# A change to a kernel

A Trainium2 kernel in raw Bass. Each change is traced through the code before it is run; then its result is given, and at the end why.

## The inputs

From the reference program:

~~~python
kernel_name = 'mk_cond_seq_d4_seqx_r4_a5e1bf'
~~~

The reference program's inputs, by name, type and shape:

~~~text
x: float32 [8, 512, 256]
cond_256: float32 [8, 64]
L0_cond_norm_w: float32 [256, 64]
L0_cond_up_w: float32 [2048, 256]
L0_cond_down_w: float32 [256, 1024]
L1_cond_Wd: float32 [128, 256]
L1_cond_bd: float32 [128]
L1_cond_Wu: float32 [256, 128]
L1_cond_bu: float32 [256]
L1_cond_Wdd: float32 [32768, 64]
L1_cond_bdd: float32 [32768]
L1_cond_Wdu: float32 [32768, 64]
L1_cond_bdu: float32 [32768]
L2_cond_attn_gamma_w: float32 [256, 64]
L2_cond_attn_beta_w: float32 [256, 64]
L2_cond_W_q: float32 [256, 256]
L2_cond_W_k: float32 [256, 256]
L2_cond_W_v: float32 [256, 256]
L2_cond_W_o: float32 [256, 256]
L2_cond_attn_alpha_w: float32 [256, 64]
L2_cond_ffn_gamma_w: float32 [256, 64]
L2_cond_ffn_beta_w: float32 [256, 64]
L2_cond_gate_w: float32 [1024, 256]
L2_cond_hidden_w: float32 [1024, 256]
L2_cond_out_w: float32 [256, 1024]
L2_cond_out_b: float32 [256]
L2_cond_ffn_alpha_w: float32 [256, 64]
L3_cond_weight: float32 [256]
L3_cond_bias: float32 [256]
L3_cond_lin_w: float32 [256, 64]
L3_cond_lin_b: float32 [256]
~~~

## The kernel

This version passes the check below. Parts that the changes do not touch are left out, as marked.

~~~python
from contextlib import ExitStack
import concourse.bass as bass
from concourse import mybir
F32 = mybir.dt.float32
F32R = mybir.dt.float32r
BF16 = mybir.dt.bfloat16
ACT = mybir.ActivationFunctionType
ALU = mybir.AluOpType
AX = mybir.AxisListType.X
P = 128
NB, L, D = 8, 512, 256
KD = D // P
C = 64
FF = 1024
KF = FF // P
BN = 128
NH, DH = 16, 16
GH = 4
# ... lines 19 to 31 stand in the diff
ROUNDS = 2
(C_NORM, C_GA, C_BA, C_AA, C_GF, C_BF, C_AF, C_LIN) = range(8)
(V_BD, V_BU, V_OB, V_W, V_B, V_LB) = range(6)
# ... lines 35 to 37 left out
def build(nc, x, xT, condT, cond_w, vec, up_wT, down_wT, gen_w, gen_base, gen_bias,
          wqT, wkT, wvT, woT, gate_wT, hid_wT, out_wT, outT):
    ctx = ExitStack()
    with ctx:
        names = [0]
        def sb(c, name, shape, dt=F32):
            names[0] += 1
            return c.enter_context(nc.sbuf_tensor(f"{name}_{names[0]}", shape, dt))
# ... lines 46 to 60 left out
        shared = sb(ctx, "shared", [P, NB * KT * D])
        b_wload = sem(ctx, "b_weights_loaded")
        c_wload = [sem(ctx, f"c_weights{n}_loaded") for n in range(3)]
        def load_attention_weights(eng):
            for n, w in enumerate((wqT, wkT, woT, wvT)):
                eng.dma_start(shared[:, n * KD * D:(n + 1) * KD * D].rearrange("p (k n) -> p k n", k=KD),
                              w.rearrange("(k p) n -> p k n", p=P)).then_inc(b_wload, 16)
        def load_ffn_weights(eng):
# ... lines 69 to 76 stand in the diff
                        gen_w, gen_base, gen_bias, xres, gen, cv, vecs, c3, w2, afob, mean_w, eps6, eps5,
                        shared, load_attention_weights, gen_dram)
        attention(nc, ExitStack(), sb, pb, sem, xres, gen, cv, vecs, mean_w, eps6,
                  qo_dram, ko_dram, den_dram, shared, b_wload, load_ffn_weights)
        feed_forward(nc, ExitStack(), sb, pb, sem, xres, gen, cv, c3, w2, afob, mean_w, eps5, outT,
                     shared, c_wload)
def quantised_block(nc, ctx, sb, pb, sem, x, xT, condT, cond_w, vec, up_wT, down_wT,
                    gen_w, gen_base, gen_bias, xres, gen, cv, vecs, c3, w2, afob, mean_w, eps6, eps5,
                    shared, load_next_weights, gen_dram):
    with ctx:
        xtok = shared[:].rearrange("p (b t d) -> p b t d", b=NB, t=KT)
# ... lines 88 to 103 left out
        base = sb(ctx, "base", [P, 512])
# ... lines 105 to 107 left out
        ident = sb(ctx, "ident", [P, P])
        ident_b = sb(ctx, "ident_b", [P, P], BF16)
# ... lines 110 to 129 left out
        S = {n: sem(ctx, "a_" + n) for n in (
            "up0_loaded up1_loaded up2_loaded up3_loaded down_loaded norm_loaded small_loaded cond_zeroed cond_loaded xT0_loaded xT1_loaded x0_loaded xT_loaded x_loaded "
            "chunk0_loaded chunk1_loaded base_loaded consts ident up_hi up_lo down_abs wsum wq_chain down_q "
# ... lines 133 to 147 left out
        def _(sp):
# ... lines 149 to 160 left out
            sp.dma_start(base[:], gen_base).then_inc(S["base_loaded"], 16)
# ... lines 162 to 171 left out
            for chunks, rows in ((NCHUNK - 1, slice(0, P - CROWS)), (NCHUNK, slice(P - CROWS, P))):
                for r in range(ROUNDS):
                    sp.wait_ge(S[f"gen{r}_stored"], 64 * chunks)
                for half in range(2):
                    sp.dma_start(gen[rows, :, half * 256:(half + 1) * 256],
                                 gen_dram[half, :, rows, :].rearrange("b p n -> p b n")).then_inc(S["gen_loaded"], 16)
# ... lines 178 to 181 left out
        def _(pool):
# ... lines 183 to 187 left out
            nc.gpsimd.memset(ident[:], 0.0).then_inc(S["ident"], 1)
            nc.gpsimd.memset(ident_b[:], 0.0).then_inc(S["ident"], 1)
            pool.wait_ge(S["ident"], 2)
            for m in (ident, ident_b):
                nc.gpsimd.affine_select(out=m[:], in_=m[:], compare_op=ALU.not_equal, fill=1.0, base=0,
                                        pattern=[[-1, P]], channel_multiplier=1).then_inc(S["ident"], 1)
        @block.scalar
        def _(act):
# ... lines 196 to 247 left out
            def store_round(cc, r):
# ... lines 249 to 253 left out
                for ct in range(4):
                    row = CROWS * cc + 2 * (4 * r + ct)
# ... lines 256 to 296 left out
        def _(dve):
            def scaled_x(b):
# ... lines 299 to 306 left out
                for k in range(KD):
                    ins = nc.vector.tensor_scalar(
# ... lines 309 to 350 left out
            def later_constants():
                dve.wait_ge(S["base_loaded"], 32)
                nc.vector.scalar_tensor_tensor(out=base[:], in0=bias[:], scalar=0.1, in1=base[:],
                                               op0=ALU.mult, op1=ALU.add).then_inc(S["basev"], 1)
# ... lines 355 to 357 left out
                for k in range(KD):
                    nc.vector.tensor_scalar(c3[:, k], tb[:, k], vecs[:, V_B, k:k + 1], vecs[:, V_W, k:k + 1],
                                            ALU.add, ALU.mult).then_inc(S["c3"], 1)
# ... lines 361 to 364 left out
            def residual(n, b, t):
# ... lines 366 to 368 left out
                nc.vector.scalar_tensor_tensor(
                    out=x1[:], in0=y_ps[:, 0:D], scalar=deq[:, t:t + 1],
                    in1=xtok[:, bass.ds(b, 1), t].rearrange("p a d -> p (a d)"),
                    op0=ALU.mult, op1=ALU.add).then_inc(S["x1"], 1)
            for i, first, last in batches(dve):
                for c in range(2):
                    for t in range(KT):
# ... lines 376 to 395 left out
                        nc.vector.tensor_scalar(asc[:], arc[:], 127.0, None, ALU.mult).then_inc(S["qchain"], 1)
# ... lines 397 to 408 left out
                        if first and u == 3:
                            dve.wait_ge(S["r0sq"], 2)
                            nc.vector.reciprocal(r0[:, KT:NT], rms[:, KT:NT]).then_inc(S["r0"], 1)
# ... lines 412 to 415 left out
            def generated(b):
                if b == 0:
                    dve.wait_ge(S["gen_loaded"], 64)
                nc.vector.scalar_tensor_tensor(out=gen[:, b], in0=gen[:, b], scalar=0.1, in1=base[:],
                                               op0=ALU.mult, op1=ALU.add).then_inc(S["gend"], 1)
# ... lines 421 to 427 left out
        def _(pe):
            def cond_products(m0, m1):
                for m in range(m0, m1):
                    for k in range(KD):
                        o = (m * KD + k) * NB
                        ins = nc.tensor.matmul(gen_ps[:, o:o + NB], condw[:, m, k * P:(k + 1) * P],
                                               cond_diag[0:C, 0, :], start=True, stop=True)
                ins.then_inc(S["cond_ps"], 1)
# ... lines 436 to 448 left out
            def up(ps, col, par, t, split=None):
                for half in range(2):
                    if split is not None:
                        pe.wait_ge(S["up_lo"], split + half)
# ... lines 453 to 455 left out
                    for s, (k, a, w) in enumerate(steps):
                        ins = nc.tensor.matmul(ps[:, half * 512:(half + 1) * 512],
# ... lines 458 to 460 left out
            def down(n):
# ... lines 462 to 464 left out
                for k in range(KF):
                    ins = nc.tensor.matmul(y_ps[:, 0:D], qT[:, k], dq[:, k], start=k == 0, stop=k == KF - 1)
                ins.then_inc(S["down"], 1)
            def transpose_q(n):
# ... lines 469 to 471 left out
                for k in range(KF):
                    ins = nc.tensor.transpose(qT_ps[:, k], q[:, k * P:(k + 1) * P], ident_b[:])
                ins.then_inc(S["qT_ps"], 1)
            def transpose_x1(n):
# ... lines 476 to 478 left out
                for k in range(KD):
                    ins = nc.tensor.transpose(x1T_ps[:, k, 0:P], x1[:, k * P:(k + 1) * P], ident[:])
                ins.then_inc(S["x1T_ps"], 1)
            def generate(cc, r, c):
                if r == 0:
                    pe.wait_ge(S[f"chunk{c}_loaded"], 16 * (cc // 2 + 1) if isinstance(cc, int) else 8 * (cc - c) + 16)
                if isinstance(cc, int) and cc == 0 and r == 0:
# ... lines 486 to 488 left out
                for ct in range(4):
                    ins = nc.tensor.matmul(gen_ps[32 * ct:32 * ct + 2 * NB, :],
                                           cond_diag[:].rearrange("p a b -> p (a b)"), chunk[c][:, 4 * r + ct],
                                           start=True, stop=True)
                ins.then_inc(S["gen_ps"], 1)
            for i, first, last in batches(pe):
                for c in range(2):
                    for t in range(KT):
# ... lines 497 to 503 left out
                        if first and u == 0:
                            pe.wait_ge(S["ident"], 4)
# ... lines 506 to 526 left out
def attention(nc, ctx, sb, pb, sem, xres, gen, cv, vecs, mean_w, eps6,
              qo_dram, ko_dram, den_dram, shared, wload, load_next_weights):
    with ctx:
# ... lines 530 to 532 left out
        g_hi = sb(ctx, "g_hi", [P, 512], F32R)
        g_lo = sb(ctx, "g_lo", [P, 512], F32R)
        hf = sb(ctx, "hf", [P, KD, L])
# ... lines 536 to 558 stand in the diff
        misc = pb(ctx, "misc_ps", [P, L])
# ... lines 560 to 566 stand in the diff
        ring = [sem(ctx, f"b_ring{g}_loaded") for g in range(NG)]
        mrow = [sem(ctx, f"b_mrow{g}_loaded") for g in range(NG)]
        block = ctx.enter_context(nc.Block())
# ... lines 570 to 578 stand in the diff
        def wait(eng, name, count):
            if not (isinstance(count, int) and count <= 0):
                eng.wait_ge(S[name], count)
        def wait_apart(eng, name, count, held):
            if isinstance(count, int):
                return wait(eng, name, count)
            value = eng.to_reg(count)
            eng.wait_ge(*held)
            eng.wait_ge(S[name], value)
        def one(ap, i):
            return ap[:, bass.ds(i, 1)]
        def qk_bank(j, m):
            return st_ps[m // 2][:, m % 2] if isinstance(j, int) and j == 0 else misc[:]
# ... lines 592 to 595 left out
        def head_of(j, i):
            return (j - 1, i + LEAD) if i + LEAD < NH else (j, i + LEAD - NH)
        def has_max(i, has_p, has_b):
            return has_b if i + LEAD < NH else has_p
        def split_group(i):
            h = (i + LEAD) % NH
            return h // GH if h % GH == GH - 1 else None
        def normalise_heads(engine, eng, f):
            wait(eng, "rcp", f + 1)
            for par in range(2):
                eng.wait_ge(S[f"opk{par}_in"], 128 * (f + 1))
            engine.tensor_tensor(opk[:], opk[:], hf[:], ALU.mult).then_inc(S["on"], 1)
        def low_heads(engine, eng, f):
            wait(eng, "on_hi", f + 1)
            engine.tensor_tensor(m_lo[:], opk[:], m_hi[:].bitcast(F32), ALU.subtract).then_inc(S["on_lo"], 1)
# ... lines 611 to 640 stand in the diff
                    wait(sp, "on_lo", b)
                sp.dma_start(den_dram[bass.ds(b, 1), GH * g:GH * (g + 1), :].rearrange("a h q -> (a h) q"),
                             oaug[g % 2][DH:DH + 97:32, :]).then_inc(S[f"oden{g % 2}_out"], 16)
                for a in range(GH):
                    h = GH * g + a
                    sp.dma_start(opk[(h % 8) * DH:(h % 8 + 1) * DH, h // 8, :], oaug[g % 2][32 * a:32 * a + DH, :]) \
                        .then_inc(S[f"opk{g % 2}_in"], 16)
            def spread_sums(f, p):
                if p is not None:
                    wait_apart(sp, "v_ps", 2 * (p + 1), (S["raw_lo"], 3))
                    sp.wait_ge(S["raw_lo"], 3)
                for half in range(2):
                    wait_apart(sp, f"oden{half}_out", 16 * NG // 2 * (f + 1), (S["raw_lo"], 3))
                    sp.wait_ge(S["raw_lo"], 3)
                for k in range(KD):
                    src = den_dram[bass.ds(f, 1), 8 * k:8 * k + 8, :].rearrange("a h q -> (a h) q")
                    sp.dma_start(hf[:, k], src.unsqueeze(1).broadcast_to([8, DH, L])).then_inc(S["den_in"], 16)
            for j, has_a, has_p, has_b, has_f in iterations(sp):
                b, p, f = j - 1, j, j - 2
                for i in range(NH):
                    if i == 0 and has_b:
# ... lines 662 to 664 left out
                    if i in (2, 6, 10) and has_b:
                        store_max(b, (i + 2) // 4)
                    if 2 <= i < 6 and has_p:
# ... lines 668 to 670 left out
                    if i == 7 and has_p:
                        load_ring(p, 0)
                    if i == 7 and has_f:
                        spread_sums(f, p if has_p else None)
                    if i == 7 and has_p:
                        load_ring(p, 1)
                    if i == 10 and has_b:
                        store_heads(b, 0)
                    if i == 11 and has_p:
                        load_ring(p, 2)
                    if i == 11 and has_b:
                        store_heads(b, 1)
                    if i == 14 and has_p:
                        store_max(p, 0)
                if isinstance(j, int) and j == NB + 1:
                    sp.wait_ge(S["av_step"], 4 * (NG * NB - 1))
# ... lines 687 to 695 stand in the diff
            for j, has_a, has_p, has_b, has_f in iterations(pool):
                a, p, b, f = j + 1, j, j - 1, j - 2
                for i in range(NH):
# ... lines 699 to 713 stand in the diff
                        wait(pool, "g_hi", a + 1)
                        sub(g_lo[:], one(gen, a).rearrange("p a n -> p (a n)"), g_hi[:].bitcast(F32)) \
                            .then_inc(S["g_lo"], 1)
                    if i == 5 and has_a:
                        wait(pool, "x1_hi", a + 1)
# ... lines 719 to 725 stand in the diff
                        low_heads(nc.gpsimd, pool, f)
        @block.scalar
        def _(act):
# ... lines 729 to 736 left out
            def copy(out, in_):
                return nc.scalar.activation(out, in_, ACT.Copy)
            def evac_heads(b, g):
                wait(act, "av_step", 4 * (NG * b + g + 1))
                wait(act, f"opk{g % 2}_in", 64 * (2 * b + g // 2))
                wait(act, f"oden{g % 2}_out", 16 * (2 * b + g // 2))
                copy(oaug[g % 2][:], av_ps[:]).then_inc(S["oaug"], 1)
            def evac_max(G, b, g):
                wait(act, "mt_ps", G + 1)
                if isinstance(G, int) and G == 0:
# ... lines 747 to 754 stand in the diff
            def root(out, count, ln_name, name):
                wait_apart(act, ln_name, count, (S["raw_hi"], 3))
                nc.scalar.activation(out, out, ACT.Exp, scale=-0.5).then_inc(S[name], 1)
            for j, has_a, has_p, has_b, has_f in iterations(act):
                a, p, b, f = j + 1, j, j - 1, j - 2
                for i in range(NH):
                    if i == 0 and has_p:
                        for k in range(KD):
                            wait(act, "t", KD * p + k + 1)
                            nc.scalar.activation(hf[:, k], hf[:, k], ACT.Identity,
                                                 bias=cv[:, C_BA, k, bass.ds(p, 1)]).then_inc(S["h"], 1)
# ... lines 766 to 771 stand in the diff
                        wait(act, "qk_ps", 4 * a)
                        copy(m_hi[:], x_all(a)).then_inc(S["x1_hi"], 1)
                    if i in (6, 7) and has_p:
                        u = i - 6
                        wait(act, "v_ps", 2 * p + u + 1)
                        wait(act, "vaug", KT * p)
                        copy(vtmp[:, 2 * u:2 * u + 2].rearrange("p t n -> p (t n)"), misc[:]).then_inc(S["vtmp"], 1)
                    if i == 8 and has_a:
                        wait(act, "l1d_ps", a + 1)
# ... lines 781 to 787 stand in the diff
                    if i == 14 and has_a:
                        log_mean(rn[:], misc[:], "suma_ps", a + 1, "lna")
                    if i == 15 and has_f:
                        log_mean(one(gen, f).rearrange("p a n -> p (a n)"), misc[:], "sumf_ps", f + 1, "lnf")
                        root(one(gen, f).rearrange("p a n -> p (a n)"), f + 1, "lnf", "rf")
                    if has_b:
                        h = NH * b + i
                        g = i // GH
                        if i % GH == 0:
                            wait(act, "av_step", 4 * (NG * b + g - 1))
# ... lines 798 to 806 stand in the diff
                                                 ACT.Exp, scale=float(DH) ** -0.5).then_inc(S["exp"], 1)
                    if i == 8 and has_f:
                        wait_apart(act, "den_in", 32 * (f + 1), (S["raw_hi"], 3))
# ... lines 810 to 812 left out
                    if i == 0 and has_p:
                        wait(act, "h", KD * (p + 1))
                        copy(m_hi[:], hf[:]).then_inc(S["h_hi"], 1)
                    if i == 1 and has_a:
                        wait(act, "l1u_ps", 2 * a)
# ... lines 818 to 828 stand in the diff
                        wait_apart(act, "x2", KD * (a + 1), (S["raw_hi"], 3))
                        nc.scalar.activation(hf[:], x_all(a), ACT.Square).then_inc(S["sqa"], 1)
                    if i == 13 and has_f:
# ... lines 832 to 837 left out
                    if i in (7, 11, 15) and has_b:
                        evac_heads(b, i // 4 - 1)
        @block.vector
        def _(dve):
            raw = shared
            nc.vector.memset(av_ps[:], 0.0).then_inc(S["av_zeroed"], 1)
            for n, w in enumerate("qko"):
                wait(dve, "raw_hi", n + 1)
# ... lines 846 to 865 stand in the diff
                    def take_maxima(tiles):
                        if has_max(i, has_p, has_b):
# ... lines 868 to 874 stand in the diff
                    if i == 1 and has_p:
                        wait(dve, "h_hi", p + 1)
                        nc.vector.tensor_tensor(m_lo[:, 1], hf[:, 1], m_hi[:, 1].bitcast(F32), ALU.subtract) \
                            .then_inc(S["h_lo1"], 1)
# ... lines 879 to 886 stand in the diff
                        nc.vector.scalar_tensor_tensor(out=x_of(a, k), in0=misc[:],
                                                       scalar=vecs[:, V_BU, k:k + 1], in1=x_of(a, k),
                                                       op0=ALU.add, op1=ALU.add).then_inc(S["x2"], 1)
                    if i in (12, 13) and has_f:
                        k = i - 12
                        wait(dve, "op_ps", KD * f + k + 1)
                        nc.vector.scalar_tensor_tensor(out=x_of(f, k), in0=misc[:],
                                                       scalar=cv[:, C_AA, k, bass.ds(f, 1)], in1=x_of(f, k),
                                                       op0=ALU.mult, op1=ALU.add).then_inc(S["x3"], 1)
                    if i == 14 and has_f:
                        wait(dve, "sqf", f + 1)
                        if has_a:
                            wait(dve, "suma_ps", a + 1)
                        nc.vector.tensor_tensor(tmp[:], hf[:, 0], hf[:, 1], ALU.add).then_inc(S["addF"], 1)
# ... lines 901 to 907 stand in the diff
                    if i == 12 and has_a:
                        wait(dve, "sqa", a + 1)
                        nc.vector.tensor_tensor(tmp[:], hf[:, 0], hf[:, 1], ALU.add).then_inc(S["addA"], 1)
                    if i == NH - 1 and has_a:
# ... lines 912 to 914 left out
                        for k in range(KD):
                            nc.vector.scalar_tensor_tensor(out=hf[:, k], in0=x_of(a, k),
                                                           scalar=cv[:, C_GA, k, bass.ds(a, 1)], in1=rn[:],
                                                           op0=ALU.mult, op1=ALU.mult).then_inc(S["t"], 1)
        @block.tensor
        def _(pe):
            free = []
            def take_misc(name_after, count_after):
                for use in free:
                    wait(pe, *use)
                free[:] = [(name_after, count_after)]
            def product(out, stat, mov, ks):
                steps = [(k, s, m) for k in ks for s, m in hi_lo_passes(stat, mov)]
                for n, (k, s, m) in enumerate(steps):
                    ins = nc.tensor.matmul(out, s(k), m(k), start=n == 0, stop=n == len(steps) - 1)
                return ins
            def cut(t, c0, n):
                return lambda k: t[:, k, c0:c0 + n]
# ... lines 933 to 948 stand in the diff
            wait(pe, "raw_lo", 3)
            pe.wait_ge(S["wv"], 1)
# ... lines 951 to 969 stand in the diff
                        kt = i % GH
                        G = NG * vb + vg
                        if kt == 0:
                            wait(pe, "exp", 2 * GH * (G + 1))
                            wait(pe, "oaug", G)
                        if vg == 0:
                            wait(pe, "vaug", KT * vb + kt + 1)
                        for c in range(GH):
                            ins = nc.tensor.matmul(av_ps[32 * c:32 * c + DH + 1, :], vaug[:, kt, GH * vg + c, :],
# ... lines 979 to 1008 stand in the diff
                        o = (m % 2) * P
                        product(qk_bank(j, m), (cut(w_hi[n], o, P), cut(w_lo[n], o, P)), moving, range(KD)) \
                            .then_inc(S["qk_ps"], 1)
                    if i in (5, 6) and has_p:
                        take_misc("vtmp", 2 * p + i - 5 + 1)
                        for t in range(2):
                            kt = 2 * (i - 5) + t
                            for k in range(KD):
                                ins = nc.tensor.matmul(misc[:, t * D:(t + 1) * D], hf[:, k, kt * P:(kt + 1) * P],
                                                       wv[:, k], start=k == 0, stop=k == KD - 1)
                        ins.then_inc(S["v_ps"], 1)
                    if i == 7 and has_a:
                        take_misc("dn_f", a + 1)
                        wait(pe, "x1_lo", a + 1)
                        wait(pe, "g_lo", a + 1)
                        product(misc[:], (lambda k: g_hi[:, k * P:(k + 1) * P], lambda k: g_lo[:, k * P:(k + 1) * P]),
                                moving, range(KD)).then_inc(S["l1d_ps"], 1)
                    if i in (9, 10) and has_a:
                        k0 = i - 9
                        take_misc("x2", KD * a + k0 + 1)
# ... lines 1029 to 1035 stand in the diff
                        wait(pe, "on_lo", f + 1)
                        product(misc[:], (cut(w_hi["o"], k0 * P, P), cut(w_lo["o"], k0 * P, P)), moving, range(KD)) \
                            .then_inc(S["op_ps"], 1)
                    if i == 13 and has_a:
                        take_misc("lna", a + 1)
                        wait(pe, "addA", a + 1)
                        nc.tensor.matmul(misc[:], mean_w[:], tmp[:], start=True, stop=True).then_inc(S["suma_ps"], 1)
                    if i == 14 and has_f:
                        take_misc("lnf", f + 1)
                        wait(pe, "addF", f + 1)
                        nc.tensor.matmul(misc[:], mean_w[:], tmp[:], start=True, stop=True).then_inc(S["sumf_ps"], 1)
def feed_forward(nc, ctx, sb, pb, sem, xres, gen, cv, c3, w2, afob, mean_w, eps5, outT,
                 shared, wload):
    with ctx:
# ... lines 1050 to 1055 left out
        h_hi = sb(ctx, "hh_hi", [P, NB, KD, L], F32R)
        h_lo = sb(ctx, "hh_lo", [P, NB, KD, L], F32R)
# ... lines 1058 to 1074 left out
        S = {n: sem(ctx, "c_" + n) for n in (
            "w_hi w_lo t h gate_done silu hid_done pf p_hi p_lo out_step "
            "y x4 xsum mean d sq sqsum var ln rstd e fin stored").split()}
        block = ctx.enter_context(nc.Block())
        def batches(eng):
            yield 0, True, False
            with eng.Fori(1, NB - 1) as b:
# ... lines 1082 to 1084 left out
        def wait(eng, name, count):
            if not (isinstance(count, int) and count <= 0):
                eng.wait_ge(S[name], count)
        def x_of(b, k):
            return xres[:, bass.ds(b, 1), k].rearrange("p a t -> p (a t)")
        def x_all(b):
            return xres[:, bass.ds(b, 1)].rearrange("p a k t -> p (a k) t")
        def part(tensor, b, k):
            return tensor[:, bass.ds(b, 1), k].rearrange("p a t -> p (a t)")
        pieces = [(n, half) for half in range(2) for n in range(3)]
        def piece(n, half):
            hi, lo = ((gate_hi, gate_lo), (hid_hi, hid_lo), (out_hi, out_lo))[n]
            src = raw[n].rearrange("p (k n) -> p k n", k=hi.shape[1])
# ... lines 1098 to 1109 left out
        def _(act):
            for n, half in pieces:
                src, hi, _ = piece(n, half)
                act.wait_ge(wload[n], 16)
                nc.scalar.activation(hi, src, ACT.Copy).then_inc(S["w_hi"], 1)
            for b, makes, ends in batches(act):
                for f in range(KF):
# ... lines 1117 to 1121 left out
                    if f == 0 and ends:
                        wait(act, "out_step", n)
                        for k in range(KD):
                            nc.scalar.activation(y[:, k], out_ps[:, k], ACT.Identity,
                                                 scale=cv[:, C_AF, k, bass.ds(b - 1, 1)],
                                                 bias=afob[:, k, bass.ds(b - 1, 1)]).then_inc(S["y"], 1)
# ... lines 1128 to 1139 left out
                    if f == 7 and ends:
                        for k in range(KD):
                            wait(act, "e", KD * (b - 1) + k + 1)
                            nc.scalar.activation(x_of(b - 1, k), d[:, k], ACT.Identity, scale=w2[:, k:k + 1],
                                                 bias=c3[:, k, bass.ds(b - 1, 1)]).then_inc(S["fin"], 1)
        @block.vector
        def _(dve):
            def split_weights(n):
                src, hi, lo = piece(*pieces[n])
# ... lines 1149 to 1151 left out
            def normalise(b, stages=(0, 1, 2)):
                if 0 in stages:
                    for k in range(KD):
                        nc.vector.scalar_tensor_tensor(out=t[:, k], in0=x_of(b, k),
                                                       scalar=cv[:, C_GF, k, bass.ds(b, 1)],
                                                       in1=gen[:, bass.ds(b, 1)].rearrange("p a n -> p (a n)"),
                                                       op0=ALU.mult, op1=ALU.mult).then_inc(S["t"], 1)
# ... lines 1159 to 1163 left out
                if 2 in stages:
                    for k in range(KD):
                        wait(dve, "h", 2 * KD * b + k + 1)
                        nc.vector.scalar_tensor_tensor(out=part(h_lo, b, k), in0=t[:, k],
                                                       scalar=cv[:, C_BF, k, bass.ds(b, 1)],
                                                       in1=part(h_hi, b, k).bitcast(F32),
                                                       op0=ALU.add, op1=ALU.subtract).then_inc(S["h"], 1)
# ... lines 1171 to 1173 left out
            for b, makes, ends in batches(dve):
                for f in range(KF):
# ... lines 1176 to 1190 left out
                    if f == 6 and ends:
                        wait(dve, "rstd", b)
                        for k in range(KD):
                            nc.vector.tensor_tensor(d[:, k], d[:, k], rstd, ALU.mult).then_inc(S["e"], 1)
# ... lines 1195 to 1207 left out
        def _(pe):
            def product(out, stat, mov, ks, first=True, last=True):
                steps = [(k, s, m) for k in ks for s, m in hi_lo_passes(stat, mov)]
                for n, (k, s, m) in enumerate(steps):
                    ins = nc.tensor.matmul(out, s(k), m(k), start=first and n == 0, stop=last and n == len(steps) - 1)
                return ins
            for b, makes, ends in batches(pe):
                moving = (lambda k: part(h_hi, b, k), lambda k: part(h_lo, b, k))
                for f in range(KF):
# ... lines 1217 to 1232 left out
                    if makes and f or ends and not f:
# ... lines 1234 to 1239 left out
                        for k in range(KD):
                            ins = product(out_ps[:, k], (lambda _: out_hi[:, g, k * P:(k + 1) * P],
# ... lines 1242 to 1288 left out
~~~

## The check

Each version is built for the chip and then run in the instruction-level simulator with its race detector on. The run must end, and the outputs must be finite and agree with the reference within bounds. A version can fail by a data race, a semaphore race, a deadlock, NaN or inf, wrong values, a read of memory that it has not written, or a refusal by the build. The simulator fills memory that was never written with NaN and refuses most reads of bytes that still belong to an earlier tile.

## Change 1, to the kernel above

~~~diff
--- before.py
+++ after.py
@@ -19,13 +19,13 @@
 NG = NH // GH
 KT = L // P
 NT = NB * KT
-SLOTS = 6
+SLOTS = 3
 QROWS = SLOTS * DH
-SROWS = QROWS + 3
-Q_PART = (0, 0, 0, 1, 1, 2)
-K_PART = (0, 1, 2, 0, 1, 0)
-STORES = 3
-LEAD = 6
+MPARTS = 2
+SROWS = QROWS + MPARTS
+HALF = P // 2
+STORES = 2
+LEAD = 7
 MAGIC = 12582912.0
 NCHUNK = NB
 CROWS = P // NCHUNK
@@ -69,8 +69,8 @@
             for n, w in enumerate((gate_wT, hid_wT, out_wT)):
                 eng.dma_start(shared[:, n * KD * FF:(n + 1) * KD * FF].rearrange("p (k n) -> p k n", n=w.shape[1]),
                               w.rearrange("(k p) n -> p k n", p=P)).then_inc(c_wload[n], 16)
-        qo_dram = nc.dram_tensor("q_parts", [NB, NH, QROWS, L], BF16, kind="Internal").ap()
-        ko_dram = nc.dram_tensor("k_parts", [NB, NH, QROWS, L], BF16, kind="Internal").ap()
+        qo_dram = nc.dram_tensor("q_parts", [NB, NH, QROWS, L], F32, kind="Internal").ap()
+        ko_dram = nc.dram_tensor("k_parts", [NB, NH, QROWS, L], F32, kind="Internal").ap()
         gen_dram = nc.dram_tensor("generated", [2, NB, P, 256], F32, kind="Internal").ap()
         den_dram = nc.dram_tensor("denominators", [NB, NH, L], F32, kind="Internal").ap()
         quantised_block(nc, ExitStack(), sb, pb, sem, x, xT, condT, cond_w, vec, up_wT, down_wT,
@@ -536,23 +536,21 @@
         m_hi = sb(ctx, "m_hi", [P, KD, L], F32R)
         m_lo = sb(ctx, "m_lo", [P, KD, L], F32R)
         rn = sb(ctx, "rn", [P, L])
-        dn_hi = sb(ctx, "dn_hi", [P, L], F32R)
-        dn_lo = sb(ctx, "dn_lo", [P, L], F32R)
         tmp = sb(ctx, "tmp", [P, L])
-        stage = [sb(ctx, f"stage{i}", [P, 3, L], BF16) for i in range(2)]
-        qring = sb(ctx, "qring", [P, NG, GH, L], BF16)
-        kring = sb(ctx, "kring", [P, NG, GH, L], BF16)
+        stage = [sb(ctx, f"stage{i}", [P, 2, L], F32R) for i in range(2)]
+        dn_hi, dn_lo = stage[0][:, 0], stage[0][:, 1]
+        qring = sb(ctx, "qring", [P, NG, GH // 2, L], F32R)
+        kring = sb(ctx, "kring", [P, NG, GH // 2, L], F32R)
         pbuf = [shared[:].rearrange("p (a k t) -> p a k t", a=GH, k=KT),
                 sb(ctx, "pbuf1", [P, GH, KT, L])[:]]
         vtmp = sb(ctx, "vtmp", [P, KT, D])
         vaug = sb(ctx, "vaug", [P, KT, NH, DH + 1])
         oaug = [sb(ctx, f"oaug{i}", [P, L]) for i in range(2)]
         opk = sb(ctx, "opk", [P, KD, L])
-        mx = sb(ctx, "mx", [P, KT, GH])
-        mr = sb(ctx, "mr", [P, KT, GH])
-        mparts = sb(ctx, "mparts", [P, KT, 3, GH], BF16)
-        mT = sb(ctx, "mT", [3 * GH, L], BF16)
-        ident_b = sb(ctx, "identb", [P, P], BF16)
+        mx = [sb(ctx, f"mx{i}", [P, KT, GH]) for i in range(2)]
+        mparts = sb(ctx, "mparts", [P, KT, MPARTS, GH], F32R)
+        mT = sb(ctx, "mT", [MPARTS * GH, L], F32R)
+        ident = sb(ctx, "ident", [P, P])
         st_ps = [pb(ctx, f"st_ps{i}", [P, 2, L]) for i in range(2)]
         mx_ps = [pb(ctx, f"mx_ps{i}", [P, L]) for i in range(2)]
         av_ps = pb(ctx, "av_ps", [P, L])
@@ -560,7 +558,7 @@
         S = {n: sem(ctx, "b_" + n) for n in (
             "wv av_zeroed raw_hi raw_lo setup identity "
             "x1_hi x1_lo g_hi g_lo l1d_ps dn_f dn_hi dn_lo l1u_ps x2 sqa addA suma_ps lna rn "
-            "t h h_hi h_lo h_lo1 qk_ps qk_hi r1 qk_mid qk_lo qk0_out qk1_out v_ps vtmp vaug "
+            "t h h_hi h_lo h_lo1 qk_ps qk_hi qk_lo qk0_out qk1_out v_ps vtmp vaug "
             "mx_ready mx_free msplit mchain mt_ps mT "
             "st_ready exp av_step oaug oden0_out oden1_out opk0_in opk1_in den_in lnd rcp on on_hi on_lo op_ps x3 "
             "sqf addF sumf_ps lnf rf").split()}
@@ -570,9 +568,9 @@
         def iterations(eng):
             def flags(j):
                 return (j, 0 <= j + 1 < NB, 0 <= j < NB, 0 <= j - 1 < NB, 0 <= j - 2 < NB)
-            for j in (-1, 0, 1):
+            for j in (-1, 0, 1, 2):
                 yield flags(j)
-            with eng.Fori(2, NB - 1) as j:
+            with eng.Fori(3, NB - 1) as j:
                 yield (j, True, True, True, True)
             for j in (NB - 1, NB, NB + 1):
                 yield flags(j)
@@ -611,30 +609,33 @@
         @block.sync
         def _(sp):
             def load_ring(b, g):
-                if not (isinstance(b, int) and b == 0):
+                if isinstance(b, int) and b == 0:
+                    sp.wait_ge(S["setup"], 2)
+                else:
                     wait_apart(sp, "st_ready", 2 * (NH * (b - 1) + GH * (g + 1)), (S["raw_lo"], 3))
                 for par in range(2):
                     sp.wait_ge(S[f"qk{par}_out"], 16 * 2 * STORES * (b + 1))
                 for dram, dst in ((qo_dram, qring), (ko_dram, kring)):
-                    sp.dma_start(dst[0:QROWS, g], dram[bass.ds(b, 1), g * GH:(g + 1) * GH, :, :]
-                                 .rearrange("a h r q -> (a r) h q")).then_inc(ring[g], 16)
+                    heads = dram[bass.ds(b, 1), g * GH:(g + 1) * GH, :, :].rearrange(
+                        "a (c s) r q -> s (a r) c q", s=2)
+                    for s in range(2):
+                        sp.dma_start(dst[s * HALF:s * HALF + QROWS, g].bitcast(F32), heads[s]).then_inc(ring[g], 16)
             def store_max(b, g):
                 wait(sp, "mT", NG * b + g + 1)
-                for part in range(3):
-                    sp.dma_start(qring[QROWS + part:QROWS + part + 1, g], mT[part * GH:(part + 1) * GH, :]) \
-                        .then_inc(mrow[g], 16)
+                for part in range(MPARTS):
+                    for s in range(2):
+                        row, src = s * HALF + QROWS + part, part * GH + s * GH // 2
+                        sp.dma_start(qring[row:row + 1, g].bitcast(F32),
+                                     mT[src:src + GH // 2, :].bitcast(F32)).then_inc(mrow[g], 16)
             def store_parts(p, m):
-                wait(sp, "qk_mid", 4 * p + m + 1)
                 wait(sp, "qk_lo", 4 * p + m + 1)
                 dram = (qo_dram, ko_dram)[m // 2]
                 rows = dram[bass.ds(p, 1), (m % 2) * 8:(m % 2) * 8 + 8, :, :].rearrange(
                     "a h (d s) q -> (a h d) s q", s=SLOTS)
-                for s0, n in ((0, 3), (3, 2), (5, 1)):
-                    if m // 2:
-                        src = stage[m % 2][:, 0:n, :]
-                    else:
-                        src = stage[m % 2][:, Q_PART[s0]:Q_PART[s0] + 1, :].broadcast_to([P, n, L])
-                    sp.dma_start(rows[:, s0:s0 + n, :], src).then_inc(S[f"qk{m % 2}_out"], 16)
+                hi, lo = stage[m % 2][:, 0:1, :], stage[m % 2][:, 1:2, :]
+                pair = stage[m % 2][:, 0:2, :] if m // 2 else hi.broadcast_to([P, 2, L])
+                for slots, src in ((slice(0, 2), pair), (slice(2, 3), hi if m // 2 else lo)):
+                    sp.dma_start(rows[:, slots, :], src.bitcast(F32)).then_inc(S[f"qk{m % 2}_out"], 16)
             def store_heads(b, g):
                 wait(sp, "oaug", NG * b + g + 1)
                 if g == 0:
@@ -687,9 +688,9 @@
                     load_next_weights(sp)
         @block.gpsimd
         def _(pool):
-            nc.gpsimd.memset(ident_b[:], 0.0).then_inc(S["identity"], 1)
+            nc.gpsimd.memset(ident[:], 0.0).then_inc(S["identity"], 1)
             pool.wait_ge(S["identity"], 1)
-            nc.gpsimd.affine_select(out=ident_b[:], in_=ident_b[:], compare_op=ALU.not_equal, fill=1.0, base=0,
+            nc.gpsimd.affine_select(out=ident[:], in_=ident[:], compare_op=ALU.not_equal, fill=1.0, base=0,
                                     pattern=[[-1, P]], channel_multiplier=1).then_inc(S["identity"], 1)
             def sub(out, a, b):
                 return nc.gpsimd.tensor_tensor(out, a, b, ALU.subtract)
@@ -699,15 +700,11 @@
                     if i == 0 and has_p:
                         wait(pool, "h_hi", p + 1)
                         sub(m_lo[:, 0], hf[:, 0], m_hi[:, 0].bitcast(F32)).then_inc(S["h_lo"], 1)
-                    if 2 <= i < 6 and has_p:
-                        m = i - 2
-                        wait(pool, "qk_mid", 4 * p + m + 1)
-                        sub(stage[m % 2][:, 2], tmp[:], stage[m % 2][:, 1]).then_inc(S["qk_lo"], 1)
                     if isinstance(j, int) and j == 1 and i == 0:
-                        pool.wait_ge(S["setup"], 2)
+                        pool.wait_ge(S["setup"], 3)
                     if i < KT and has_b:
                         wait(pool, "vtmp", 2 * b + i // 2 + 1)
-                        wait_apart(pool, "av_step", 4 * (NG * b - 1) + i + 1, (S["setup"], 2))
+                        wait_apart(pool, "av_step", 4 * (NG * b - 1) + i + 1, (S["setup"], 3))
                         nc.gpsimd.tensor_copy(vaug[:, i, :, 0:DH], vtmp[:, i].rearrange("p (h d) -> p h d", d=DH)) \
                             .then_inc(S["vaug"], 1)
                     if i == 1 and has_a:
@@ -719,7 +716,7 @@
                         sub(m_lo[:], x_all(a), m_hi[:].bitcast(F32)).then_inc(S["x1_lo"], 1)
                     if i == 8 and has_a:
                         wait(pool, "dn_hi", a + 1)
-                        sub(dn_lo[:], tmp[:], dn_hi[:].bitcast(F32)).then_inc(S["dn_lo"], 1)
+                        sub(dn_lo, tmp[:], dn_hi.bitcast(F32)).then_inc(S["dn_lo"], 1)
                     if i == 9 and has_f and has_b:
                         normalise_heads(nc.gpsimd, pool, f)
                     if i == 10 and has_f and has_b:
@@ -747,8 +744,8 @@
                     pass
                 else:
                     pb_, pg = (b, g - 1) if g else (b - 1, NG - 1)
-                    act.wait_ge(mrow[pg], 48 * (pb_ + 1))
-                copy(mT[:], misc[0:3 * GH, 0:L // 2].bitcast(BF16)).then_inc(S["mT"], 1)
+                    act.wait_ge(mrow[pg], 32 * MPARTS * (pb_ + 1))
+                copy(mT[:], misc[0:MPARTS * GH, :]).then_inc(S["mT"], 1)
             def log_mean(out, ps, ready, count, name):
                 wait(act, ready, count)
                 nc.scalar.activation(out, ps, ACT.Ln, bias=eps6[:]).then_inc(S[name], 1)
@@ -766,6 +763,8 @@
                     if 2 <= i < 6 and has_p:
                         m = i - 2
                         wait(act, "qk_ps", 4 * p + m + 1)
+                        if m == 0:
+                            wait(act, "l1u_ps", KD * (p + 1))
                         wait(act, f"qk{m % 2}_out", 16 * STORES * (2 * p + m // 2))
                         copy(stage[m % 2][:, 0], qk_bank(j, m)).then_inc(S["qk_hi"], 1)
                     if i == 5 and has_a:
@@ -781,7 +780,9 @@
                         nc.scalar.activation(tmp[:], misc[:], ACT.Relu, bias=vecs[:, V_BD, 0:1]) \
                             .then_inc(S["dn_f"], 1)
                         wait(act, "dn_f", a + 1)
-                        copy(dn_hi[:], tmp[:]).then_inc(S["dn_hi"], 1)
+                        if has_p:
+                            wait(act, "qk0_out", 16 * STORES * 2 * (p + 1))
+                        copy(dn_hi, tmp[:]).then_inc(S["dn_hi"], 1)
                     if i == 10 and has_f:
                         wait(act, "on", f + 1)
                         copy(m_hi[:], opk[:]).then_inc(S["on_hi"], 1)
@@ -798,9 +799,9 @@
                         if isinstance(b, int) and b == 0 and i == 0:
                             wait(act, "raw_lo", 3)
                         for half in range(2):
-                            if half == 1 and i in (2, 6, 10):
-                                evac_max(NG * b + (i + 2) // 4, b, (i + 2) // 4)
-                            if half == 1 and i == 14 and has_p:
+                            if half == 1 and i in (1, 5, 9):
+                                evac_max(NG * b + (i + 3) // 4, b, (i + 3) // 4)
+                            if half == 1 and i == 13 and has_p:
                                 evac_max(NG * p, p, 0)
                             wait(act, "st_ready", 2 * h + half + 1)
                             nc.scalar.activation(pbuf[g % 2][:, i % GH, 2 * half:2 * half + 2], st_ps[half][:],
@@ -818,11 +819,8 @@
                         copy(g_hi[:], one(gen, a).rearrange("p a n -> p (a n)")).then_inc(S["g_hi"], 1)
                     if i == 14 and has_a:
                         root(rn[:], a + 1, "lna", "rn")
-                    if i == 14 and has_p and not has_b:
+                    if i == 13 and has_p and not has_b:
                         evac_max(NG * p, p, 0)
-                    if 2 <= i < 6 and has_p:
-                        wait(act, "r1", 4 * p + i - 2 + 1)
-                        copy(stage[i % 2][:, 1], tmp[:]).then_inc(S["qk_mid"], 1)
                     if i == 11 and has_a:
                         if has_f:
                             wait(act, "on", f + 1)
@@ -846,20 +844,17 @@
                 nc.vector.tensor_tensor(w_lo[w][:].rearrange("p k n -> p (k n)"), raw[:, n * 512:(n + 1) * 512],
                                         w_hi[w][:].rearrange("p k n -> p (k n)").bitcast(F32),
                                         ALU.subtract).then_inc(S["raw_lo"], 1)
-            nc.vector.memset(kring[QROWS:P], 1.0).then_inc(S["setup"], 1)
+            for s in range(2):
+                nc.vector.memset(kring[s * HALF + 32:(s + 1) * HALF].bitcast(F32), 1.0).then_inc(S["setup"], 1)
             nc.vector.memset(vaug[:], 1.0).then_inc(S["setup"], 1)
-            def split_max(G):
+            def split_max(G, g):
                 wait(dve, "mt_ps", G)
                 wait(dve, "mx_free", 16 * (G + 1))
-                m3 = [mparts[:, :, n] for n in range(3)]
-                nc.vector.tensor_scalar(m3[0], mx[:], -1.0, None, ALU.mult).then_inc(S["mchain"], 1)
-                dve.wait_ge(S["mchain"], 4 * G + 1)
-                nc.vector.scalar_tensor_tensor(out=mr[:], in0=mx[:], scalar=-1.0, in1=m3[0],
+                m_hi_part, m_lo_part = mparts[:, :, 0], mparts[:, :, 1]
+                nc.vector.tensor_scalar(m_hi_part, mx[g % 2][:], -1.0, None, ALU.mult).then_inc(S["mchain"], 1)
+                dve.wait_ge(S["mchain"], 2 * G + 1)
+                nc.vector.scalar_tensor_tensor(out=m_lo_part, in0=mx[g % 2][:], scalar=-1.0, in1=m_hi_part.bitcast(F32),
                                                op0=ALU.mult, op1=ALU.subtract).then_inc(S["mchain"], 1)
-                dve.wait_ge(S["mchain"], 4 * G + 2)
-                nc.vector.tensor_copy(m3[1], mr[:]).then_inc(S["mchain"], 1)
-                dve.wait_ge(S["mchain"], 4 * G + 3)
-                nc.vector.tensor_tensor(m3[2], mr[:], m3[1], ALU.subtract).then_inc(S["mchain"], 1)
             for j, has_a, has_p, has_b, has_f in iterations(dve):
                 a, p, b, f = j + 1, j, j - 1, j - 2
                 for i in range(NH):
@@ -868,7 +863,8 @@
                             mb, h = head_of(j, i)
                             for qt in tiles:
                                 wait(dve, "mx_ready", KT * (NH * mb + h) + qt + 1)
-                                nc.vector.tensor_reduce(mx[:, qt, h % GH:h % GH + 1], mx_ps[qt % 2][:], AX,
+                                col = h % 2 * (GH // 2) + h % GH // 2
+                                nc.vector.tensor_reduce(mx[h // GH % 2][:, qt, col:col + 1], mx_ps[qt % 2][:], AX,
                                                         ALU.max).then_inc(S["mx_free"], 1)
                     early = 1 if i in (1, 2, 10) else 2
                     take_maxima(range(early))
@@ -879,8 +875,8 @@
                     if 2 <= i < 6 and has_p:
                         m = i - 2
                         wait(dve, "qk_hi", 4 * p + m + 1)
-                        wait(dve, "qk_lo", 4 * p + m)
-                        nc.vector.tensor_tensor(tmp[:], qk_bank(j, m), stage[m % 2][:, 0], ALU.subtract).then_inc(S["r1"], 1)
+                        nc.vector.tensor_tensor(stage[m % 2][:, 1], qk_bank(j, m), stage[m % 2][:, 0].bitcast(F32),
+                                                ALU.subtract).then_inc(S["qk_lo"], 1)
                     if i in (10, 11) and has_a:
                         k = i - 10
                         wait(dve, "l1u_ps", KD * a + k + 1)
@@ -901,7 +897,7 @@
                     take_maxima(range(early, KT))
                     if has_max(i, has_p, has_b) and split_group(i) is not None:
                         mb, h = head_of(j, i)
-                        split_max(NG * mb + split_group(i))
+                        split_max(NG * mb + split_group(i), split_group(i))
                     if i == 9 and has_f and not has_b:
                         normalise_heads(nc.vector, dve, f)
                         low_heads(nc.vector, dve, f)
@@ -933,16 +929,17 @@
             moving = (cut(m_hi, 0, L), cut(m_lo, 0, L))
             def transposed_max(G, b):
                 take_misc("mT", G + 1)
-                pe.wait_ge(S["mchain"], 4 * (G + 1))
+                pe.wait_ge(S["mchain"], 2 * (G + 1))
                 for qt in range(KT):
-                    out = misc[0:3 * GH, qt * P // 2:(qt + 1) * P // 2].bitcast(BF16)
-                    ins = nc.tensor.transpose(out, mparts[:, qt].rearrange("p c h -> p (c h)"), ident_b[:])
+                    ins = nc.tensor.transpose(misc[0:MPARTS * GH, qt * P:(qt + 1) * P],
+                                              mparts[:, qt].rearrange("p c h -> p (c h)").bitcast(F32), ident[:])
                 ins.then_inc(S["mt_ps"], 1)
             def max_scores(mb, h, qt):
                 n = KT * (NH * mb + h) + qt
                 wait(pe, "mx_free", n - 1)
-                nc.tensor.matmul(mx_ps[qt % 2][:], qring[0:QROWS, h // GH, h % GH, qt * P:(qt + 1) * P],
-                                 kring[0:QROWS, h // GH, h % GH, :], start=True, stop=True) \
+                r = h % 2 * HALF
+                nc.tensor.matmul(mx_ps[qt % 2][:], qring[r:r + QROWS, h // GH, h % GH // 2, qt * P:(qt + 1) * P],
+                                 kring[r:r + QROWS, h // GH, h % GH // 2, :], start=True, stop=True) \
                     .then_inc(S["mx_ready"], 1)
             pe.wait_ge(S["identity"], 2)
             pe.wait_ge(S["av_zeroed"], 1)
@@ -951,19 +948,19 @@
             for j, has_a, has_p, has_b, has_f in iterations(pe):
                 a, p, b, f = j + 1, j, j - 1, j - 2
                 if not isinstance(j, int):
-                    free[:] = [("mT", NG * (j - 1) + 1)]
+                    free[:] = [("lnf", j - 2)]
                 elif j == NB - 1:
                     free[:] = [("lnf", j - 2)]
                 if isinstance(j, int) and j == 1:
-                    pe.wait_ge(S["setup"], 2)
+                    pe.wait_ge(S["setup"], 3)
                 for i in range(NH):
                     if has_max(i, has_p, has_b):
                         mb, h = head_of(j, i)
                         mg = h // GH
                         if h % GH == 0 or (isinstance(j, int) and j == 0 and i == NH - LEAD):
-                            pe.wait_ge(ring[mg], 32 * (mb + 1))
+                            pe.wait_ge(ring[mg], 64 * (mb + 1))
                     if has_b and i % GH == 0:
-                        pe.wait_ge(mrow[i // GH], 48 * (b + 1))
+                        pe.wait_ge(mrow[i // GH], 32 * MPARTS * (b + 1))
                     has_av = (has_b and i >= GH) or (has_f and i < GH)
                     def weigh_values():
                         vb, vg = (b, i // GH - 1) if i >= GH else (f, NG - 1)
@@ -979,30 +976,28 @@
                                                    pbuf[vg % 2][:, c, kt, :], start=kt == 0, stop=kt == KT - 1)
                         ins.then_inc(S["av_step"], 1)
                     for half in range(2):
-                        if has_max(i, has_p, has_b):
-                            for qt in ((0, 1), (2,))[half]:
-                                max_scores(mb, h, qt)
                         if has_b:
-                            hh = NH * b + i
-                            g = i // GH
-                            wait(pe, "exp", 2 * hh + half - 1)
-                            for c in range(2):
-                                kt = 2 * half + c
-                                ins = nc.tensor.matmul(st_ps[half][:, c], kring[0:SROWS, g, i % GH, kt * P:(kt + 1) * P],
-                                                       qring[0:SROWS, g, i % GH, :], start=True, stop=True)
+                            wait(pe, "exp", 2 * (NH * b + i) + half - 1)
+                        for kt in (2 * half, 2 * half + 1):
+                            if has_b:
+                                g, r = i // GH, i % 2 * HALF
+                                ins = nc.tensor.matmul(st_ps[half][:, kt % 2],
+                                                       kring[r:r + SROWS, g, i % GH // 2, kt * P:(kt + 1) * P],
+                                                       qring[r:r + SROWS, g, i % GH // 2, :], start=True, stop=True)
+                            if has_max(i, has_p, has_b):
+                                max_scores(mb, h, kt)
+                        if has_b:
                             ins.then_inc(S["st_ready"], 1)
                         if half == 0 and has_av:
                             weigh_values()
-                        if half == 0 and i in (2, 6, 10) and has_b:
-                            transposed_max(NG * b + (i + 2) // 4, b)
-                        if half == 0 and i == 14 and has_p:
+                        if half == 0 and i in (1, 5, 9) and has_b:
+                            transposed_max(NG * b + (i + 3) // 4, b)
+                        if half == 0 and i == 13 and has_p:
                             transposed_max(NG * p, p)
-                    if has_max(i, has_p, has_b):
-                        max_scores(mb, h, 3)
                     if 1 <= i < 5 and has_p:
                         m = i - 1
                         if not (isinstance(j, int) and j == 0):
-                            take_misc("r1", 4 * p + m + 1)
+                            take_misc("qk_lo", 4 * p + m + 1)
                         wait(pe, "h_lo", p + 1)
                         wait(pe, "h_lo1", p + 1)
                         n = "qk"[m // 2]
@@ -1029,7 +1024,7 @@
                         wait(pe, "dn_lo", a + 1)
                         o = KD * P + k0 * P
                         product(misc[:], (lambda k: g_hi[:, o:o + P], lambda k: g_lo[:, o:o + P]),
-                                (lambda k: dn_hi[:], lambda k: dn_lo[:]), range(1)).then_inc(S["l1u_ps"], 1)
+                                (lambda k: dn_hi, lambda k: dn_lo), range(1)).then_inc(S["l1u_ps"], 1)
                     if i in (11, 12) and has_f:
                         k0 = i - 11
                         take_misc("x3", KD * f + k0 + 1)
~~~

### Trace

1. Hunks in order.
 - Constants: SLOTS 3, QROWS 48, MPARTS 2, SROWS 50, HALF 64, STORES 2, LEAD 7.
 - `qo_dram`/`ko_dram` become F32.
 - SBUF: stage and rings become F32R, `dn_hi/dn_lo` alias `stage[0]`, `mx` is doubled, `mr` goes, `ident` is F32.
 - Semaphores `r1`, `qk_mid` go.
 - Loop peels j=2; Fori starts at 3.
 - SP: `load_ring`, `store_max`, `store_parts`.
 - Pool: identity, `setup` 3, no third split.
 - ACT: mrow count, mT copy, `l1u_ps` and `qk0_out` waits, evacuation at i=1,5,9,13.
 - DVE: memsets, two-part `split_max`, column permutation, `qk_lo`.
 - PE: F32 transposes, row offset r, `free`, ring and mrow counts, interleaved scores and maxima.

2. Space. The rings stay at 32 KiB per partition (2·4·2·2048). Stage goes from 6 to 8 KiB, 4 KiB of dn disappears, and mT and ident add about 1.3 KiB. The total falls. PSUM tensors are unchanged.

3. Slots. For q, slots 0:2 take hi broadcast and slot 2 takes lo. For k they take hi, lo, hi. Products are hh, hl, lh, so the scores are right. `(a h d) s q` has 8·16=128 rows against stage's 128. Each m issues 2 DMAs, 32 per m, 64 per parity per p. `16*2*STORES*(b+1)` is 64(b+1), and ACT's `16*STORES*(2*p+m//2)` is 32(2p+m//2). Both agree.

4. Head placement. `(c s)` with s=2 puts local head 2c+s at partitions 64s..64s+47, column c. PE reads r=`h%2*HALF`, column `h%GH//2`: local head 3 gives s=1, c=1. Four loads per group give 64; PE waits `64*(mb+1)`.

5. Maximum rows. DVE writes column `h%2*2 + h%4//2`, which is 2s+c. The transpose gives mT row 4·part+2s+c. `store_max` takes rows 4·part+2s and the next into partition 64s+48+part, columns c=0,1. Four DMAs give 64 per group, matching both `32 * MPARTS` waits. Partitions 48, 49, 112, 113 of kring must be one: the memsets cover 32..63 and 96..127. The DMA then overwrites 32..47 and 96..111. Could that DMA race the memset? For b=0 every `load_ring` waits `setup` 2, the two kring memsets, issued before vaug on the FIFO DVE. Later loads follow st_ready. Closed.

6. Split chain. With LEAD 7, h%4==3 occurs at i=0,4,8 (groups 1,2,3 of b) and i=12 (group 0 of p). PE transposes at i=1,5,9,13 with G=NG*b+(i+3)//4 giving 1,2,3, then NG*p. mchain is 2 per group: DVE waits 2G+1, PE 2(G+1). `mx_free` 16(G+1) covers four heads of four tiles. Reusing mparts waits `mt_ps` G. `mx[g%2]` matches `h//GH%2`. F32 mparts with F32 ident into F32 misc, 8 by 512, fits one bank.

7. Alias `dn_hi = stage[0][:,0]`. Does ACT at i=8 overwrite a stage still being stored? It waits `qk0_out` 64(p+1), all of m=0 and m=2. Pool's dn_lo follows dn_hi. Does the next m=0 copy overwrite dn under PE? At iteration j, ACT waits `l1u_ps` KD*(p+1); iteration j-1 had a=p and made exactly that. For j=0 it is 2, from j=-1; for j=7 it is 16, from a=7. DVE's write to slot 1 follows `qk_hi`. Both directions are covered.

8. tmp lost the r1 writer. Its next writer is ACT's relu at i=8, after `l1d_ps`; PE issued the preceding sumf/suma read earlier, and the Trainium skill says matmuls complete in program order. addA at i=12 is behind sqa, x2, l1u_ps and dn_lo. At j=7 addF follows op_ps through x3. No tmp hazard remains.

9. misc ownership. At j≥3 the previous iteration ends with sumf for f=j-3, released by lnf count j-2: j=3 gives 1, j=6 gives 4, j=7 gives 5. That equals the new `free`. At j=2 the Python list still holds `("lna", 2)` from j=1, where has_f is false; hence the peel. Within an iteration: i=1 mT, then qk_lo four times, i=5 mT, vtmp twice, dn_f, i=9 mT, x2, x3, i=13 mT, lna, lnf. qk_lo follows qk_hi, so both readers are finished.

10. Row tiles and banks. Heads on partitions 0 and 64 use different row tiles, and the Trainium skill's PSUM page says different row tiles may not write one bank together. Score head i and maximum head i+7 have opposite parity but use st_ps and mx_ps, different banks. Consecutive heads in mx_ps[0]: tile n waits `mx_free` n-1, so tile n-2 has been reduced. For st_ps[half], `exp` 2hh+half-1 covers the previous head. At j=0 st_ps holds q/k results; the first score at j=1 depends on the ring load, hence on qk_out and qk_lo. No overlap.

11. Deadlock, iteration i=2. PE max3 needs reduce 1; DVE does reduce 0, then qk_lo m=0, needing qk_hi from ACT, needing qk_ps of PE i=1. Available. PE i=1's product waits mT, evacuated in ACT's half 1 of i=1, after half 0 of the transpose. At i=5 the transpose waits qk_lo m=3; DVE first takes reduces 0 and 1, whose matmuls precede the transpose. At i=10 DVE takes reduce 0 then x2, needing PE i=9. At i=13 the transpose waits x3 of that i, after max0 and max1, with op_ps from i=12. suma then waits mT from ACT half 1. At j=0 the branch `i == 13 and has_p and not has_b` evacuates. No cycle.

12. SP order: i=2 store_max(b,1), i=6 group 2, i=10 group 3, i=14 group 0 of p. ACT's mrow waits at i=5, 9, 13 and the next i=1 ask for the preceding one. Group 3 is needed for maxima at i=5 now rather than 6; the printed load sites omit it and the deciding line is left out.

13. Ring reuse. `ins.then_inc(S["st_ready"])` now names the score matmul, with max_scores(3) issued after it. Can a load overwrite what that maximum reads? At head 4g+3 the maximum reads head 4g+10, group g+2, whereas the load fills g. Disjoint. The group g maxima were issued long before.

14. Operand legality: the DVE memsets start at 32 and 96 for 32 partitions. HWDGE transfers are F32 on both sides by bitcast, so no cast. K=48 or 50 at partition 64 fits a 64-row tile. DVE subtractions read one PSUM input and one SBUF input.

15. No fault found. The riskiest access is dn in `stage[0]`, closed by `qk0_out` 64(p+1) before and `l1u_ps` KD*(p+1) after; the next is misc at i=1, closed by `("lnf", j - 2)`. The forecast is a pass, with residual doubt in the unseen SP lines.

Verdict before the run: it passes the check (chance of passing: 84 in 100).

### Result

The version passed the check. It also gave the right result on a Trainium2 chip.

## Why change 1 passed

A near version failed with a data race:

~~~text
RaceCondition: Single-core race (core 0)
WRITE(mx_80) without proper synchronization with prior op READ(mx_80) which is DVE instruction #380, but this WRITE is only synchronized with DVE instructions through #379.
Prior Instruction I-4862 : DVE TensorScalarPtr wait:S[b_mchain]>=1 out=[dt.float32r@mparts_81_set+4:[[32, 128], [8, 4], [1, 4]]] in=[dt.float32@mx_80_set:[[16, 128], [1, 16]], -1, dt.float32@mparts_81_set:[[32, 128], [8, 4], [1, 4]]] op0=AluOpType.mult reverse0=False op1=AluOpType.subtract reverse1=False apply_transpose=False is_tensor_scalar_addr=False is_scalar_tensor_tensor=True is_tensor_tensor_scan=False negate_second_output=False  update:S[b_mchain]++1
[cut]
~~~

From that version to this one:

~~~diff
--- before.py
+++ after.py
@@ -548,5 +548,5 @@
         oaug = [sb(ctx, f"oaug{i}", [P, L]) for i in range(2)]
         opk = sb(ctx, "opk", [P, KD, L])
-        mx = sb(ctx, "mx", [P, KT, GH])
+        mx = [sb(ctx, f"mx{i}", [P, KT, GH]) for i in range(2)]
         mparts = sb(ctx, "mparts", [P, KT, MPARTS, GH], F32R)
         mT = sb(ctx, "mT", [MPARTS * GH, L], F32R)
@@ -848,11 +848,11 @@
                 nc.vector.memset(kring[s * HALF + 32:(s + 1) * HALF].bitcast(F32), 1.0).then_inc(S["setup"], 1)
             nc.vector.memset(vaug[:], 1.0).then_inc(S["setup"], 1)
-            def split_max(G):
+            def split_max(G, g):
                 wait(dve, "mt_ps", G)
                 wait(dve, "mx_free", 16 * (G + 1))
                 m_hi_part, m_lo_part = mparts[:, :, 0], mparts[:, :, 1]
-                nc.vector.tensor_scalar(m_hi_part, mx[:], -1.0, None, ALU.mult).then_inc(S["mchain"], 1)
+                nc.vector.tensor_scalar(m_hi_part, mx[g % 2][:], -1.0, None, ALU.mult).then_inc(S["mchain"], 1)
                 dve.wait_ge(S["mchain"], 2 * G + 1)
-                nc.vector.scalar_tensor_tensor(out=m_lo_part, in0=mx[:], scalar=-1.0, in1=m_hi_part.bitcast(F32),
+                nc.vector.scalar_tensor_tensor(out=m_lo_part, in0=mx[g % 2][:], scalar=-1.0, in1=m_hi_part.bitcast(F32),
                                                op0=ALU.mult, op1=ALU.subtract).then_inc(S["mchain"], 1)
             for j, has_a, has_p, has_b, has_f in iterations(dve):
@@ -865,5 +865,5 @@
                                 wait(dve, "mx_ready", KT * (NH * mb + h) + qt + 1)
                                 col = h % 2 * (GH // 2) + h % GH // 2
-                                nc.vector.tensor_reduce(mx[:, qt, col:col + 1], mx_ps[qt % 2][:], AX,
+                                nc.vector.tensor_reduce(mx[h // GH % 2][:, qt, col:col + 1], mx_ps[qt % 2][:], AX,
                                                         ALU.max).then_inc(S["mx_free"], 1)
                     early = 1 if i in (1, 2, 10) else 2
@@ -898,5 +898,5 @@
                     if has_max(i, has_p, has_b) and split_group(i) is not None:
                         mb, h = head_of(j, i)
-                        split_max(NG * mb + split_group(i))
+                        split_max(NG * mb + split_group(i), split_group(i))
                     if i == 9 and has_f and not has_b:
                         normalise_heads(nc.vector, dve, f)
~~~

The easiest place to break was the reuse of `mx` by the Vector engine itself. `split_max` for group G reads `mx` twice, and the second read, the `scalar_tensor_tensor`, brings `mchain` to 2G+2. Nothing on the Vector engine waits for that count before the next head's `tensor_reduce`.

In the near version that reduce wrote the same `mx`. The message shows it for G=0: the reader waits `S[b_mchain]>=1`, it is DVE #380, and the write is synchronized only through #379.

Here `mx[h // GH % 2]` sends group G+1 to the other buffer. The first reduce of group G+2, which returns to the old one, follows `split_max` of G+1. That call passes `dve.wait_ge(S["mchain"], 2 * G + 1)` with its own G, which is 2G+3 in the old count and so covers 2G+2. For G=0 the wait is 3 against the 2 needed. NG=4 is even, so the parity holds across batches.

The kernel before the change had one `mx`, but two later chain operations waited `4 * G + 2` and `4 * G + 3`; dropping the third part removed those waits.

The deciding rule is the message's: issue order on the Vector engine does not order a write after an earlier read. The near version's behaviour on a chip was not run.

The trace in hindsight. The forecast was right. Steps 7 and 9 closed real risks, the `stage[0]` alias and the ownership of `misc`. The riskiest reuse was missed: step 6 checked only that "`mx[g%2]` matches `h//GH%2`" and never asked what orders the next reduce after the last read of `mx`, although the removed `mchain` waits had done that.

Step 9 is false in "still holds `("lna", 2)` from j=1": there a=2, and `take_misc("lna", a + 1)` leaves `("lna", 3)`. The other counts recompute. Step 14's "DVE subtractions read one PSUM input and one SBUF input" holds for the changed `qk_lo` subtraction but not for the one in `split_max`, which reads `mx` and `mparts`, both in SBUF and both from partition 0; the forecast does not depend on it.

Step 12 rested on the left-out load of ring group 3; the pass settles that doubt for the simulator, and the right result on the chip agrees.

To carry over. When a change shortens a chain of operations on one engine, list the waits that go with the removed operations and check what now orders the next write of each buffer after its last read; with two buffers, count whether the intervening group's wait covers that read.
